# A change to a kernel

A Trainium2 kernel in raw Bass. Each change is traced through the code before it is run; then its result is given, and at the end why.

## The inputs

From the reference program:

~~~python
kernel_name = 'mk_gnn_preln_d4_gnn_r8_d6eeb2'
~~~

The reference program's inputs, by name, type and shape:

~~~text
x: float32 [1250, 512]
src: int32 [21250]
dst: int32 [21250]
edge_attr_128: float32 [21250, 128]
edge_weight: float32 [21250]
edge_weight1: float32 [21250, 1]
L0_gnn_W_self: float32 [512, 512]
L0_gnn_W_neigh: float32 [512, 512]
L0_gnn_bias: float32 [512]
L0_gnn_gamma: float32 [512]
L0_gnn_beta: float32 [512]
L1_gnn_W1: float32 [512, 256]
L1_gnn_b1: float32 [256]
L1_gnn_W2: float32 [256, 512]
L1_gnn_b2: float32 [512]
L2_gnn_W1: float32 [512, 640]
L2_gnn_b1: float32 [512]
L2_gnn_W2: float32 [512, 512]
L2_gnn_b2: float32 [512]
L2_gnn_W_ih: float32 [1536, 512]
L2_gnn_W_hh: float32 [1536, 512]
L2_gnn_b_ih: float32 [1536]
L2_gnn_b_hh: float32 [1536]
L2_gnn_gamma: float32 [512]
L2_gnn_beta: float32 [512]
L2_gnn_run_mean: float32 [512]
L2_gnn_run_var: float32 [512]
L3_gnn_W: float32 [512, 512]
L3_gnn_b: float32 [512]
~~~

## The kernel

This version passes the check below. Parts that the changes do not touch are left out, as marked.

~~~python
from contextlib import ExitStack
import numpy as np
import concourse.bass as bass
from concourse import mybir
F32 = mybir.dt.float32
I32 = mybir.dt.int32
F32R = mybir.dt.float32r
BF16 = mybir.dt.bfloat16
ALU = mybir.AluOpType
ACT = mybir.ActivationFunctionType
AX_X = mybir.AxisListType.X
P = 128
N = 1250
E = 21250
D = 512
DH = 256
DE = 128
NT = -(-N // P)
KT = D // P
LAST = N - (NT - 1) * P
JV = E // P
REST = E - JV * P
COL = 8
J = -(-(JV + 1) // COL) * COL
PAIR = 2 * P
CELLS = NT * NT
CELL_CHUNKS = (E + CELLS * (P - 1)) // P
CELL_CHUNKS = -(-CELL_CHUNKS // 8) * 8
DST_PAIRS = -(-((E + NT * (PAIR - 1)) // PAIR) // 4) * 4
DST_CHUNKS = 2 * DST_PAIRS
AW = CELLS * P
SPARE = 2
SPAN = 512 // (CELLS + 1)
SPANS = -(-J // SPAN)
EW = DE + 4
LN_EPS = 1e-5
BN_EPS = 1e-5
GROUP = 8
TURN = 8
def at_least(eng, semaphore, value):
    if not isinstance(value, int) or value > 0:
        eng.wait_ge(semaphore, value)
def numbered(names):
    return {name: n for n, name in enumerate(names)}
def build_gnn(nc, x_in, src_in, dst_in, attr_in, w_in, w1_in, w_self, w_neigh, b0, gamma0, beta0,
              w1_1, b1_1, w2_1, b2_1, w1_2, b1_2, w2_2, b2_2, w_ih, w_hh, b_ih, b_hh,
              gamma2, beta2, mean2, var2, w_3, b_3, out):
    cell_rows = nc.dram_tensor("cell_rows", (P * (CELL_CHUNKS + SPARE), 4), F32, kind="Internal").ap()
    dst_rows = nc.dram_tensor("dst_rows", (P * (DST_CHUNKS + SPARE), EW), F32, kind="Internal").ap()
    p_rows = nc.dram_tensor("p_rows", (NT * P, D), F32, kind="Internal").ap()
    stored_blocks = ["w1h", "hh0", "hh1", "hh2", "w3"]
    wt_names = stored_blocks + ["m0", "m1", "m2"]
    wt_dram = {n: nc.dram_tensor("wt_" + n, (P, KT * D), F32, kind="Internal").ap() for n in wt_names}
    c_dram = [nc.dram_tensor(f"c{k}", (P, D), F32, kind="Internal").ap() for k in range(3)]
    z_dram = nc.dram_tensor("z", (P, NT * D), F32, kind="Internal").ap()
    ys_dram = nc.dram_tensor("ys", (P, NT * D), F32, kind="Internal").ap()
    adj3_dram = nc.dram_tensor("adj3", (P, AW), F32, kind="Internal").ap()
    w1e_dram = nc.dram_tensor("wt_w1e", (P, D), F32, kind="Internal").ap()
    with ExitStack() as ctx:
        def sb(name, shape, dt=F32):
            return ctx.enter_context(nc.sbuf_tensor(name, shape, dt))
        def sem(name):
            return ctx.enter_context(nc.semaphore(name))
        def sb_under(name, shape, dt):
            with nc.sbuf_tensor(name, shape, dt) as tensor:
                return tensor
# ... lines 67 to 72 left out
        arena = sb("arena", [P, 2 * AW + 3 * NT * D])
# ... lines 74 to 81 left out
        tiles = sb("tiles", [P, 4, D])
        vec = sb("vec", [P, 3, D])
        free = sb("free", [P, 2 * D + 2 * P])
        cellm = free[:, 0:CELL_CHUNKS * 4].rearrange("p (c w) -> p c w", c=CELL_CHUNKS)
        pay1 = sb("pay1", [P, J, 4])
# ... lines 87 to 97 left out
        deg = sb("deg", [P, 2 * NT])
        invc = sb("invc", [P, NT])
        dinv = sb("dinv", [P, NT])
        dmask = sb("dmask", [P, NT])
        tabf = sb("tabf", [P, 4])
        places_at = sb("places_at", [1, CELL_CHUNKS + DST_PAIRS], I32)
        cell_at = places_at[:, 0:CELL_CHUNKS]
        dst_at = places_at[:, CELL_CHUNKS:]
        gidx = sb("gidx", [P, 2 * SPAN], I32)
        cring = tiles[:, 3, 0:2 * SPAN * 4].rearrange("p (a c w) -> p a c w", a=2, c=SPAN)
        pb = [ctx.enter_context(nc.psum_tensor(f"pb{n}", [P, 512], F32)) for n in range(8)]
        adj3 = adj.rearrange("p (m c d) -> p m c d", m=2, c=CELLS)
        wst = g[:, 0:2 * KT * 640].rearrange("p (b k f) -> p b k f", b=2, k=KT)
        B1 = CELLS + 1
        B2 = NT + 1
        O_PARTS = [0, 9, 18, 27, SPANS]
        BATCHES = [0, 2, 6, 14, 24, SPANS]
        scur = [0]
        def sort_part(words, dt=F32):
            a = adj[:, scur[0]:scur[0] + words]
            scur[0] += words
            return a if dt is F32 else a.bitcast(dt)
        oh1 = sort_part(B1 * J // 2, BF16).rearrange("p (j b) -> p j b", j=J)
        picked = sort_part(2 * SPAN * B1).rearrange("p (a j b) -> p a j b", a=2, j=SPAN)
        row_of = sort_part(SPANS * P // 2, BF16).rearrange("p (g m) -> p g m", g=SPANS)
        later = sort_part((P + SPANS) // 2 + 1, BF16)
# ... lines 124 to 133 left out
        def temp(words, dt=F32):
            a = xf[:, cursor[0]:cursor[0] + words]
            cursor[0] += words
            return a if dt is F32 else a.bitcast(dt)
# ... lines 138 to 151 left out
        before = temp(B1)
# ... lines 153 to 161 left out
        assert cursor[0] <= NT * D
        assert GROUP * P + GROUP // 2 * 3 * P <= arena.shape[1] - 3 * AW
        spare = arena[:, 3 * AW:]
        ohs = spare[:, 0:GROUP * P].rearrange("p (c s) -> p c s", c=GROUP)
        ohd_a = spare[:, GROUP * P:(GROUP + 12) * P].rearrange("p (c m d) -> p c m d", c=4, m=3)
        ohd_b = tiles[:].rearrange("p b f -> p (b f)")[:, 0:12 * P].rearrange("p (c m d) -> p c m d", c=4, m=3)
        deg_parts = spare[:, 0:2 * NT * P].rearrange("p (m t d) -> p m t d", m=2, t=NT)
        def ohd(k, n):
            return ohd_a[:, k:k + n] if k < 4 else ohd_b[:, k - 4:k - 4 + n]
        hf = h.rearrange("p t d -> p (t d)")
        w2_raw = hf[:, 0:KT * D].rearrange("p (k f) -> p k f", k=KT)
        m_out = hf[:, KT * D:2 * KT * D].rearrange("p (k f) -> p k f", k=KT)
        b2_wide = hf[:, 2 * KT * D:2 * KT * D + D].rearrange("p (k f) -> p k f", k=KT)
        c_out = hf[:, 2 * KT * D + D:2 * KT * D + 2 * D]
        b2_col = vec[:, 0, 0:KT]
        early = adj[:, 0:6 * D].rearrange("p (b f) -> p b f", b=6)
        he, ye = early[:, 0:4], early[:, 4:6]
        y0 = tiles[:, 2:4]
        hT = tiles[:, 0:2].rearrange("p b (k n) -> p b k n", k=KT)
        g1 = g[:, 0:NT * DH].rearrange("p (t f) -> p t f", t=NT)
        x1 = g[:, NT * DH:2 * NT * DH].rearrange("p (t f) -> p t f", t=NT)
        a1 = tiles[:, 2, :].rearrange("p (b f) -> p b f", b=2)
        a1T = tiles[:, 3, :].rearrange("p (b k n) -> p b k n", b=2, k=2)
        y1 = tiles[:, 0:2]
        w1_sb = ws[:, 1].rearrange("p k f -> p (k f)")[:, 0:KT * DH].rearrange("p (k f) -> p k f", k=KT)
        w2_sb = ws[:, 1].rearrange("p k f -> p (k f)")[:, KT * DH:KT * DH + 2 * D].rearrange("p (k f) -> p k f", k=2)
# ... lines 188 to 191 left out
        def adj_part(words):
            a = adj[:, acur[0]:acur[0] + words]
            acur[0] += words
            return a
# ... lines 196 to 229 left out
        step = sem("step")
# ... lines 231 to 234 left out
        x1_ready = sem("x1_ready")
        square_ready, root_ready = sem("square_ready"), sem("root_ready")
        sums_clear = sem("sums_clear")
        for_act, act_read = sem("for_act"), sem("act_read")
        for_dve, dve_read = sem("for_dve"), sem("dve_read")
        pool_passed = sem("pool_passed")
        c_scattered = [[sem(f"c_scattered{a}_{k}") for k in range(SPAN)] for a in range(2)]
        cells_indexed, edges_indexed = sem("cells_indexed"), sem("edges_indexed")
        cells_loaded = sem("cells_loaded")
        e_loaded = [sem(f"e_loaded{k}") for k in range(2)]
        e_ready = sem("e_ready")
        e_scattered = [sem(f"e_scattered{k}") for k in range(COL)]
        x_free = sem("x_free")
        src_distance, src_hot = sem("src_distance"), sem("src_hot")
        dst_hot, weighted = sem("dst_hot"), sem("weighted")
        block_done, block_added = sem("block_done"), sem("block_added")
        adj3_stored = [sem(f"adj3_stored{k}") for k in range(4)]
        adj3_loaded = [sem(f"adj3_loaded{k}") for k in range(2)]
        deg_ready = sem("deg_ready")
        w2_loaded, m_stored = sem("w2_loaded"), sem("m_stored")
        b2_loaded, b2_ready = sem("b2_loaded"), sem("b2_ready")
        xe_loaded = [sem(f"xe_loaded{k}") for k in range(NT)]
# ... lines 257 to 285 left out
        DINV_AFTER = 5
# ... lines 287 to 301 left out
        A = numbered(act_jobs)
        dve_jobs = ["before", "total"] + [("slot", g) for g in range(SPANS)] + ["prefix2", "tables"] + [("ys", t) for t in range(NT)]
        def sums_then(a, y):
            order = [(a, 0), (a, 1)]
            for t in range(NT):
                order += ([(a, t + 2)] if t + 2 < NT else []) + [(y, t)]
            return order
# ... lines 309 to 314 left out
        V = numbered(dve_jobs)
# ... lines 316 to 319 left out
        ROOT = numbered(root_jobs)
# ... lines 321 to 324 left out
        def act_bank(job):
            return pb[A[job] % 4]
        def dve_bank(job):
            return pb[4 + V[job] % 4]
        def e_bank(k):
            return pb[(2, 3, 6, 7)[k % 4]]
        block = ctx.enter_context(nc.Block())
        def store_weights(sp, n):
            sp.wait_ge(act_read, wj[n])
            if n == 0:
                sp.dma_start(w1e_dram, tiles[:, 0]).then_inc(wt_stored[0], 16)
            sp.dma_start(wt_dram[blocks[n][0]], ws[:, n % 2].rearrange("p k f -> p (k f)")).then_inc(wt_stored[n % 2], 16)
        @block.sync
        def _(sp):
            def column(dst, src1d, done):
                sp.dma_start(dst[:, 0:JV], src1d[0:JV * P].rearrange("(p j) -> p j", j=JV)).then_inc(done, 16)
                sp.dma_start(dst[0:REST, JV:JV + 1], src1d[JV * P:E].rearrange("(p j) -> p j", j=1)).then_inc(done, 16)
            sp.wait_ge(const_ready, 1)
            column(srci, src_in, ends_loaded)
            column(dsti, dst_in, ends_loaded)
            column(wt_t, w_in, edges_loaded)
            column(w1t_t, w1_in.rearrange("e a -> (e a)"), edges_loaded)
            sp.wait_ge(zero_ready, 1)
            zc = (CELL_CHUNKS + SPARE) * 4
            sp.dma_start(cell_rows.rearrange("(p c) w -> p (c w)", p=P), h.rearrange("p t d -> p (t d)")[:, 0:zc]).then_inc(cells_zeroed, 16)
            for k in range(KT):
                sp.dma_start(b2_col[:, k:k + 1], b2_2[k * P:(k + 1) * P].rearrange("(p a) -> p a", a=1)).then_inc(b2_loaded, 16)
            zd = (DST_CHUNKS + SPARE) * EW
            part = zd // 6
            dz = dst_rows.rearrange("(p c) w -> p (c w)", p=P)
            for k in range(6):
                sp.dma_start(dz[:, k * part:(k + 1) * part], h.rearrange("p t d -> p (t d)")[:, 0:part]).then_inc(zeroed, 16)
            for n, (name, third) in enumerate(blocks):
                if n >= 2:
                    sp.wait_ge(for_act, wj[n - 2])
                wide = DE + D if name == "w1h" else D
                raw = raw_src[name]
                sp.dma_start(wst[:, n % 2, :, 0:wide],
# ... lines 363 to 368 left out
                if blocks[n - 2][0][0:2] == "ih":
                    gate = blocks[n - 2][1]
                    sp.wait_ge(act_read, A[("c", gate)] + 1)
                    sp.dma_start(wt_dram[f"m{gate}"], m_out.rearrange("p k f -> p (k f)")).then_inc(m_stored, 16)
                    sp.dma_start(c_dram[gate], c_out).then_inc(m_stored, 16)
            sp.wait_ge(b2_ready, 1)
            for k, v in enumerate((b0, gamma0, beta0)):
# ... lines 376 to 387 left out
                    sp.dma_start(ys_dram[:, (t - 2) * D:(t - 1) * D], ye[:, t % 2]).then_inc(ye_stored[t % 2], 16)
            sp.wait_ge(for_dve, V[("ys", NT - 1)] + 1)
            for k in range(4):
                sp.wait_ge(he_stored[k], 16 * ((NT + 3 - k) // 4))
            sp.dma_start(ws[:].rearrange("p b k f -> p (b k f)"), z_dram[:, 0:2 * KT * D]).then_inc(z_loaded[0], 16)
            for a in range(2):
                for k in range(SPAN):
                    full = a == 0 or k < J - SPAN * (SPANS - 1)
                    sp.wait_ge(c_scattered[a][k], 16 * (SPANS // 2 - (not full)))
            sp.dma_start(free[:, 0:CELL_CHUNKS * 4],
                         cell_rows.rearrange("(p c) w -> p (c w)", p=P)[:, 0:CELL_CHUNKS * 4]).then_inc(cells_loaded, 16)
            edge_v = attr_in[0:JV * P, :].rearrange("(p j) f -> p j f", j=JV)
            for q in range(2):
                sp.dma_start(ering[:, 4 * q:4 * q + 4, 0:DE], edge_v[:, 4 * q:4 * q + 4, :]).then_inc(e_loaded[q], 16)
            sp.wait_ge(block_added, CELL_CHUNKS)
            edges3 = [0, NT * D, (NT + 2 * KT) * D, 2 * NT * D, AW]
            def store3(k):
                part3 = slice(edges3[k], edges3[k + 1])
                sp.dma_start(adj3_dram[:, part3], matrices[:, 2, part3]).then_inc(adj3_stored[k], 16)
            store3(2)
            store3(0)
            sp.wait_ge(adj3_stored[2], 16)
            sp.dma_start(hf[:, 2 * KT * D:], z_dram[:, 2 * KT * D:]).then_inc(z_loaded[1], 16)
            store3(3)
            store3(1)
# ... lines 413 to 418 left out
            def edge_turn(i, last):
                for q in range(2):
                    for k in range(4 * q, 4 * q + 4):
                        sp.wait_ge(e_scattered[k], 16 * i)
                    if not last or q == 0:
                        sp.dma_start(ering[:, 4 * q:4 * q + 4, 0:DE],
                                     edge_v[:, bass.ds(COL * i + 4 * q, 4), :]).then_inc(e_loaded[q], 16)
                    else:
                        k = JV - COL * i
                        sp.dma_start(ering[:, 4:k, 0:DE], edge_v[:, COL * i + 4:JV, :]).then_inc(e_loaded[q], 16)
                        sp.dma_start(ering[0:REST, k, 0:DE], attr_in[JV * P:E, :]).then_inc(e_loaded[q], 16)
            edge_turn(1, False)
            sp.wait_ge(x_free, 2)
# ... lines 432 to 437 left out
            sp.wait_ge(wt_stored[1], 16 * 2)
            sp.wait_ge(m_stored, 16 * 6)
            sp.wait_ge(for_dve, V[("a1", NT - 1)] + 1)
            sp.dma_start(b1_v, b1_2.rearrange("(a f) -> a f", a=1).to_broadcast([P, D])).then_inc(b1_loaded, 16)
# ... lines 442 to 451 left out
            def rows_turn(i):
                for q in range(2):
                    at_least(sp, turned, GROUP * i + 4 * q - 4)
                    at_least(sp, g_ready, 4 * i + 2 * q - 2)
                    at_least(sp, hot_ready, GROUP * i + 4 * q - 4)
                    sp.dma_start(erow[:, 4 * q:4 * q + 4], edge_t[:, bass.ds(GROUP * i + 4 * q, 4), :]).then_inc(erow_landed[q], 16)
            for t in range(NT):
# ... lines 459 to 462 left out
                sp.wait_ge(dve_read, V[("p2", t)] + 1)
                sp.dma_start(p_rows[t * P:(t + 1) * P, :], tiles[:, 2 + t % 2]).then_inc(p_stored[t % 2], 16)
            gru_names = ["m0", "m1", "m2", "hh0", "hh1", "hh2"]
            for i, name in enumerate(gru_names):
# ... lines 467 to 477 left out
            def load_adj3(t):
                sp.dma_start(adj_part3[:, t % 2], adj3_dram.rearrange("p (t s d) -> p t s d", t=NT, s=NT)[:, t]
                             ).then_inc(adj3_loaded[t % 2], 16)
# ... lines 481 to 485 left out
            for t in range(NT):
                n = P if t + 1 < NT else LAST
                sp.wait_ge(x_done, t + 1)
                sp.dma_start(out[t * P:t * P + n, :], xs[0:n, t]).then_inc(stored, 16)
            sp.wait_ge(stored, 16 * NT)
        @block.gpsimd
        def _(pool):
            def passed():
                pool.sem_inc(pool_passed, 1)
            nc.gpsimd.memset(srci, 0)
            nc.gpsimd.memset(dsti, NT * P)
            nc.gpsimd.memset(wt_t, 0.0)
            nc.gpsimd.memset(w1t_t, 0.0).then_inc(const_ready, 1)
            nc.gpsimd.iota(iob_f, [[1, J]], base=0, channel_multiplier=0,
                           allow_small_or_imprecise_dtypes=True)
            nc.gpsimd.iota(pidx, [[P, 3]], base=0, channel_multiplier=1,
                           allow_small_or_imprecise_dtypes=True).then_inc(iota_ready, 1)
            nc.gpsimd.memset(ident[:], 1.0).then_inc(const_ready, 1)
            nc.gpsimd.memset(tri, 1.0).then_inc(const_ready, 1)
            pool.wait_ge(const_ready, 3)
            nc.gpsimd.affine_select(out=ident[:], in_=ident[:], compare_op=ALU.is_equal, fill=0.0, base=0,
                                    pattern=[[1, P]], channel_multiplier=-1).then_inc(const_ready, 1)
            nc.gpsimd.affine_select(out=tri, in_=tri, compare_op=ALU.is_gt, fill=0.0, base=0,
                                    pattern=[[1, P]], channel_multiplier=-1).then_inc(const_ready, 1)
            nc.gpsimd.iota(iota1[:], [[1, P]], base=1, channel_multiplier=0,
                           allow_small_or_imprecise_dtypes=True).then_inc(const_ready, 1)
            nc.gpsimd.memset(onesq, 1.0).then_inc(const_ready, 1)
            nc.gpsimd.memset(ones[:], 1.0).then_inc(const_ready, 1)
            pool.wait_ge(cells_zeroed, 16)
            passed()
            pool.wait_ge(weights_copied, 1)
            passed()
            def index_span(i, a, n=SPAN):
                for k in range(n):
                    at_least(pool, c_scattered[a][k], 16 * i)
                passed()
                c = bass.ds(SPAN * (2 * i + a), n)
                nc.gpsimd.tensor_copy(cring[:, a, 0:n], pay1[:, c, :])
                nc.gpsimd.tensor_copy(gidx[:, SPAN * a:SPAN * a + n], idx1[:, c]).then_inc(cells_indexed, 1)
            def scatter_span(i, a, prepare_next, n=SPAN):
                pool.wait_ge(cells_indexed, 2 * i + a + 1)
                passed()
                for k in range(n):
                    if k == 3 and prepare_next:
                        prepare_next()
                    nc.gpsimd.indirect_dma_start(cell_rows[:, :], bass.IndirectOffsetOnAxis(gidx[:, SPAN * a + k:SPAN * a + k + 1], 0),
                                                 cring[:, a, k], None).then_inc(c_scattered[a][k], 16)
            rest = J - SPAN * (SPANS - 1)
            for n in range(len(BATCHES) - 1):
                first, last = BATCHES[n] // 2, BATCHES[n + 1] // 2 - 1
                final = n == len(BATCHES) - 2
                pool.wait_ge(order_ready[0], n + 1)
                passed()
                index_span(first, 0)
                if last > first:
                    with pool.Fori(first, last) as i:
                        scatter_span(i, 0, lambda: index_span(i, 1))
                        scatter_span(i, 1, lambda: index_span(i + 1, 0))
                scatter_span(last, 0, lambda: index_span(last, 1, rest if final else SPAN))
                scatter_span(last, 1, None, rest if final else SPAN)
            pool.wait_ge(cells_loaded, 16)
            def weights_turn(i):
                for q in range(TURN // 2):
                    pool.wait_ge(dst_hot, TURN // 2 * i + q + 1)
                    passed()
                    hot = ohd(2 * q, 2)
                    nc.gpsimd.tensor_tensor(hot[:, :, 1:3], hot[:, :, 0:1].to_broadcast([P, 2, 2, P]),
                                            cellm[:, bass.ds(TURN * i + 2 * q, 2), 2:4].unsqueeze(3).to_broadcast([P, 2, 2, P]),
                                            ALU.mult).then_inc(weighted, 1)
            weights_turn(0)
            with pool.Fori(1, CELL_CHUNKS // TURN) as i:
                weights_turn(i)
            pool.wait_ge(order_ready[1], 1)
            passed()
            pool.wait_ge(zeroed, 16 * 6)
            turns = J // COL
            nc.gpsimd.memset(ering[:, :, DE + 2:EW], 0.0).then_inc(e_ready, 1)
            def prepare_edges(i, q):
                for k in range(4 * q, 4 * q + 4):
                    at_least(pool, e_scattered[k], 16 * i)
                passed()
                c = bass.ds(COL * i + 4 * q, 4)
                nc.gpsimd.tensor_copy(ering[:, 4 * q:4 * q + 4, DE:DE + 2], pay2[:, c, :]).then_inc(e_ready, 1)
                nc.gpsimd.tensor_copy(gidx[:, 4 * q:4 * q + 4], idx2[:, c]).then_inc(edges_indexed, 1)
            def scatter_edges(i, q, prepare_next, last=False):
                pool.wait_ge(e_loaded[q], 16 * i + (32 if last and q else 16))
                passed()
                pool.wait_ge(e_ready, 2 * i + q + 2)
                passed()
                pool.wait_ge(edges_indexed, 2 * i + q + 1)
                passed()
                for k in range(4 * q, 4 * q + 4):
                    if k == 4 * q + 3 and prepare_next:
                        prepare_next()
                    nc.gpsimd.indirect_dma_start(dst_rows[:, :], bass.IndirectOffsetOnAxis(gidx[:, k:k + 1], 0),
                                                 ering[:, k, :], None).then_inc(e_scattered[k], 16)
# ... lines 582 to 588 left out
            scatter_edges(turns - 1, 1, None, True)
            pool.wait_ge(h_ready, 2 * NT)
            nc.gpsimd.memset(g, 0.0).then_inc(sums_clear, 1)
            for k in range(2):
                pool.wait_ge(p_stored[k], 16 * (NT // 2))
            def gather_turn(i):
                for q in range(4):
                    at_least(pool, summed, GROUP * i + 2 * q - 6)
                    pool.wait_ge(erow_landed[q // 2], 16 * i + 16)
                    passed()
                    nc.gpsimd.tensor_copy(gidx[:, 2 * q:2 * q + 2], erow_i[:, 2 * q:2 * q + 2, DE]).then_inc(g_ready, 1)
                    pool.wait_ge(g_ready, 4 * i + q + 1)
                    passed()
                    for k in (2 * q, 2 * q + 1):
                        nc.gpsimd.indirect_dma_start(rows[:, k, :], None, p_rows[:, :],
                                                     bass.IndirectOffsetOnAxis(gidx[:, k:k + 1], 0)).then_inc(g_landed[k], 16)
# ... lines 605 to 608 left out
        def _(act):
            def copy_job(job, dst, src=None):
                act.wait_ge(for_act, A[job] + 1)
                b = act_bank(job)
                nc.scalar.copy(dst, b[:, 0:src] if src else b[:]).then_inc(act_read, 1)
            act.wait_ge(edges_loaded, 16 * 4)
            nc.scalar.copy(pay1[:, :, 2], wt_t)
            nc.scalar.copy(pay1[:, :, 3], w1t_t).then_inc(weights_copied, 1)
            for n in range(len(blocks)):
                m = n - 2
# ... lines 619 to 626 left out
                if blocks[n][0][0:2] == "ih":
                    gate = blocks[n][1]
                    if gate:
                        act.wait_ge(m_stored, 32 * gate)
                    for k in range(KT):
                        copy_job(("m", gate, k), m_out[:, k])
                    copy_job(("c", gate), c_out)
            def flat(t4):
                return t4.rearrange("p k n -> p (k n)")
            def one_hot_sources():
                def turn(i):
                    for q in range(TURN // 2):
                        at_least(act, block_done, TURN * i + 2 * q - 6)
                        for k in (2 * q, 2 * q + 1):
                            ins = nc.scalar.activation(ohs[:, k], iota1[:], ACT.Abs,
                                                       bias=cellm[:, bass.ds(TURN * i + k, 1), 0:1].rearrange("p a w -> p (a w)"))
                        ins.then_inc(src_distance, 1)
                        act.wait_ge(src_distance, TURN // 2 * i + q + 1)
                        two = ohs[:, 2 * q:2 * q + 2].rearrange("p c s -> p (c s)")
                        nc.scalar.activation(two, two, ACT.Relu, bias=1.0, scale=-1.0).then_inc(src_hot, 1)
                turn(0)
                with act.Fori(1, CELL_CHUNKS // TURN) as i:
                    turn(i)
            def root(job, ap):
                act.wait_ge(square_ready, ROOT[job] + 1)
                nc.scalar.activation(ap, ap, ACT.Sqrt).then_inc(root_ready, 1)
            act.wait_ge(wt_stored[0], 32)
            root(("he", 0), one_rstd[:])
            root(("he", 1), one_rstd[:])
            for t in range(NT):
                if t >= 2:
                    act.wait_ge(for_dve, V[("ys", t - 2)] + 1)
                copy_job(("hsT", t), flat(hT[:, t % 2]))
                if t + 2 < NT:
                    root(("he", t + 2), one_rstd[:])
                if t:
                    copy_job(("zs", t - 1), he[:, (t - 1) % 4])
            copy_job(("zs", NT - 1), he[:, (NT - 1) % 4])
            act.wait_ge(cells_loaded, 16)
            act.wait_ge(for_act, wj[len(blocks) - 1])
            one_hot_sources()
            copy_job("deg0", deg[:, 0:NT], NT)
            def load_ys(t):
                nc.scalar.dma_start(y0[:, t % 2], ys_dram[:, t * D:(t + 1) * D]).then_inc(ys_loaded[t % 2], 16)
            load_ys(0)
            load_ys(1)
            for t in range(NT):
                if t == DINV_AFTER:
# ... lines 675 to 707 left out
            def turned1(t):
                if t >= 2:
                    act.wait_ge(for_dve, V[("y1", t - 2)] + 1)
                copy_job(("a1T", t), flat(a1T[:, t % 2]), DH)
# ... lines 712 to 727 left out
            def turned_copy(c, k):
                act.wait_ge(turned, c + 1)
                at_least(act, edge_mm, c - 3)
                nc.scalar.copy(erowT[:, k % 4], pb[k % 2][:, 0:P]).then_inc(turned_read, 1)
            def relu(c, k):
                act.wait_ge(msg_added, c + 1)
                at_least(act, summed, c - 3)
                nc.scalar.activation(high[:, k % 4], rows[:, k % GROUP], ACT.Relu).then_inc(high_ready, 1)
            def hot(c, k):
                act.wait_ge(turned, c + 1)
                nc.scalar.activation(hot_far[:, k % 2], iota1[:], ACT.Abs, bias=erow[:, k % GROUP, DE + 1:DE + 2]).then_inc(hot_distance, 1)
                at_least(act, summed, c - 3)
                act.wait_ge(hot_distance, c + 1)
                nc.scalar.activation(hot_dst[:, k % 4], hot_far[:, k % 2], ACT.Relu, bias=1.0, scale=-1.0).then_inc(hot_ready, 1)
# ... lines 742 to 745 left out
            def turn(i, last):
                for k in range(GROUP):
                    c = GROUP * i + k
                    if not last or k < GROUP - 3:
                        turned_copy(c + 3, k + 3)
                    if not last or k < GROUP - 1:
                        hot(c + 1, k + 1)
                        relu(c + 1, k + 1)
# ... lines 754 to 758 left out
            def copies(t):
                if t >= 2:
                    act.wait_ge(for_dve, V[("in", t - 2)] + 1)
                copy_job(("r2T", t), r2T[t % 2])
                copy_job(("hgT", t), hgT[t % 2])
            def high_matrix(t):
                act.wait_ge(adj3_loaded[t % 2], 16 * (t // 2 + 1))
                if t >= 2:
                    act.wait_ge(for_dve, V[("agg3", t - 2)] + 1)
                nc.scalar.copy(a3[:, t % 2, 0], adj_part3[:, t % 2]).then_inc(high3, 1)
            def high_rows(k):
                act.wait_ge(h_ready, 2 * NT + k + 1)
                nc.scalar.copy(h3[:, 0, k], h[:, k]).then_inc(high3, 1)
# ... lines 772 to 791 left out
            def turned3(t):
                if t >= 2:
                    act.wait_ge(for_dve, V[("y3", t - 2)] + 1)
                copy_job(("agg3T", t), flat(hT[:, t % 2]))
# ... lines 796 to 801 left out
        def _(pe):
            def to_act(job):
                at_least(pe, act_read, A[job] - 3)
                return act_bank(job)
            def to_dve(job):
                at_least(pe, dve_read, V[job] - 3)
                return dve_bank(job)
            def turn_tile(job, tile):
                b = to_act(job)
                k = tile.shape[-1] // P
                for q in range(k):
                    ins = nc.tensor.transpose(b[:, q * P:(q + 1) * P], tile[:, q * P:(q + 1) * P], ident[:])
                ins.then_inc(for_act, 1)
            def sort_products(job, cols):
                b = to_dve(job)
                nc.tensor.matmul(b[:, 0:cols], tri, ptot[:, 0:cols], start=True, stop=True)
                nc.tensor.matmul(b[:, 128:128 + cols], onesq, ptot[:, 0:cols], start=True, stop=True).then_inc(for_dve, 1)
            def linear(job, parts, wide):
                b, done = (to_dve(job), for_dve) if job in V else (to_act(job), for_act)
                n = sum(x.shape[1] for x, _ in parts)
                m = 0
                for x, w in parts:
                    for k in range(x.shape[1]):
                        ins = nc.tensor.matmul(b[:, 0:wide], x[:, k], w[:, k], start=m == 0, stop=m == n - 1)
                        m += 1
                ins.then_inc(done, 1)
            def turn_weights(n):
                pe.wait_ge(raw_loaded[n % 2], 16 * (n // 2 + 1))
                for k in range(5 if n == 0 else KT):
                    b = to_act(("w", n, k))
                    f = (k * P) % 640
                    for o in range(KT):
                        ins = nc.tensor.transpose(b[:, o * P:(o + 1) * P], wst[:, n % 2, o, f:f + P], ident[:])
                    ins.then_inc(for_act, 1)
            def columns(g):
                return min(SPAN, J - SPAN * g)
            def hot_span(g, n):
                return oh1[:, SPAN * g:SPAN * g + n].rearrange("p j b -> p (j b)")
            def count_span(g):
                n = columns(g) * B1
                for job, left in (("before", later[:, SPANS - 1 - g:SPANS - 1 - g + P]), ("total", ones_b)):
                    ins = nc.tensor.matmul(dve_bank(job)[:, 0:n], left, hot_span(g, columns(g)), start=g == 0, stop=g == SPANS - 1)
                    if g == SPANS - 1:
                        ins.then_inc(for_dve, 1)
            def rank_span(g):
                b = to_dve(("slot", g))
                n = columns(g)
                nc.tensor.matmul(b[:, 0:n * B1], below, hot_span(g, n), start=True, stop=False)
                for k in range(1, n):
                    nc.tensor.matmul(b[:, k * B1:n * B1], ones_b, hot_span(g, n - k), start=False, stop=False)
                for part in (base_hi, base_lo):
                    ins = nc.tensor.matmul(b[:, 0:n * B1], row_of[:, g], part.unsqueeze(1).to_broadcast([P, n, B1]),
                                           start=False, stop=part is base_lo)
                ins.then_inc(for_dve, 1)
# ... lines 856 to 888 left out
            def build_blocks():
                def turn(i):
                    for k in range(TURN):
                        at_least(pe, block_added, TURN * i + k - 3)
                        if k % 2 == 0:
                            pe.wait_ge(src_hot, TURN // 2 * i + k // 2 + 1)
                            pe.wait_ge(weighted, TURN // 2 * i + k // 2 + 1)
                        nc.tensor.matmul(pb[k % 4][:, 0:3 * P], ohs[:, k], ohd(k, 1).rearrange("p a m d -> p (a m d)"),
                                         start=True, stop=True).then_inc(block_done, 1)
                turn(0)
                with pe.Fori(1, CELL_CHUNKS // TURN) as i:
                    turn(i)
# ... lines 901 to 910 left out
            def matrix(m, t):
                return adj3[:, m, t * NT:(t + 1) * NT]
            def sum_neighbours(job, blocks_of, rows_of, wide):
                b = to_dve(job)
                for s in range(NT):
                    ins = nc.tensor.matmul(b[:, 0:wide], blocks_of[:, s], rows_of[:, s, 0:wide],
                                           start=s == 0, stop=s == NT - 1)
                ins.then_inc(for_dve, 1)
            def sum0(t, tiles_of):
                b = to_dve(("y0", t))
                for s in tiles_of:
                    ins = nc.tensor.matmul(b[:], matrix(0, t)[:, s], ws[:, s // KT, s % KT] if s < 2 * KT else h[:, s],
                                           start=s == 0, stop=s == NT - 1)
                if tiles_of[-1] == NT - 1:
                    ins.then_inc(for_dve, 1)
            def degrees(m):
                pe.wait_ge(deg_ready, m + 1)
                b = to_act(f"deg{m}")
                for t in range(NT):
                    ins = nc.tensor.matmul(b[:, t:t + 1], deg_parts[:, m, t], ones[:], start=True, stop=True)
                ins.then_inc(for_act, 1)
            pe.wait_ge(block_added, CELL_CHUNKS)
            pe.wait_ge(z_loaded[0], 16)
            for t in range(2):
# ... lines 935 to 960 left out
            def turn1(t):
                pe.wait_ge(dve_read, V[("a1", t)] + 1)
                turn_tile(("a1T", t), a1[:, t % 2])
# ... lines 964 to 982 left out
            def t_edges(i, k):
                c = GROUP * i + k
                pe.wait_ge(erow_landed[k // 4], 16 * i + 16)
                at_least(pe, turned_read, c - 1)
                nc.tensor.transpose(pb[k % 2][:, 0:P], erow[:, k, 0:DE], ident[:]).then_inc(turned, 1)
            def m_edges(i, k):
                c = GROUP * i + k
                pe.wait_ge(turned_read, c + 1)
                at_least(pe, msg_added, c - 3)
                nc.tensor.matmul(e_bank(k)[:], erowT[:, k % 4], w1e_sb, start=True, stop=True).then_inc(edge_mm, 1)
            def s_edges(i, k):
                c = GROUP * i + k
                pe.wait_ge(msg_ready, c + 1)
                pe.wait_ge(hot_ready, c + 1)
                if k % 2 == 0:
                    at_least(pe, sums_added, GROUP // 2 * i + k // 2 - 1)
                sums, hot = pb[4 + (k // 2) % 2][:], hot_dst[:, k % 4]
                nc.tensor.matmul(sums, hot, high[:, k % 4], start=k % 2 == 0, stop=False)
                nc.tensor.matmul(sums, hot, low_part[:, k % 4], start=False, stop=k % 2 == 1).then_inc(summed, 1)
# ... lines 1002 to 1005 left out
            def turn(i, first, last):
                for k in range(GROUP):
                    if not last or k < GROUP - 3:
                        t_edges(i + (k + 3) // GROUP, (k + 3) % GROUP)
                    if not last or k < GROUP - 2:
                        m_edges(i + (k + 2) // GROUP, (k + 2) % GROUP)
                    if not (first and k == 0):
                        s_edges(i if k else i - 1, (k - 1) % GROUP)
# ... lines 1014 to 1021 left out
            def blocks4(tile):
                return tile.rearrange("p (k n) -> p k n", k=KT)
            def turns2(t):
                turn_tile(("r2T", t), r2[:, t])
                turn_tile(("hgT", t), h[:, t])
# ... lines 1027 to 1037 left out
            def sum_neighbours3(t):
                b = to_dve(("agg3", t))
                pe.wait_ge(low3, A_LOW3[t])
                for k in range(NT):
                    if t == 0:
                        pe.wait_ge(low3, k + 2)
                    for left, right in ((0, 0), (0, 1), (1, 0)):
                        ins = nc.tensor.matmul(b[:], a3[:, t % 2, left, k], h3[:, right, k], start=k == 0 and left + right == 0,
                                               stop=k == NT - 1 and left == 1)
                ins.then_inc(for_dve, 1)
            def turn3(t):
                pe.wait_ge(dve_read, V[("agg3", t)] + 1)
                turn_tile(("agg3T", t), tiles[:, 2 + t % 2])
# ... lines 1051 to 1060 left out
        @block.vector
        def _(dve):
            chain = [0]
            def link(ins):
                chain[0] += 1
                ins.then_inc(step, 1)
                dve.wait_ge(step, chain[0])
            vts, vtt, vstt = nc.vector.tensor_scalar, nc.vector.tensor_tensor, nc.vector.scalar_tensor_tensor
            hz = h.rearrange("p t d -> p (t d)")
            zc = (CELL_CHUNKS + SPARE) * 4
            nc.vector.memset(hz[:, 0:zc], 0.0)
            nc.vector.memset(hz[:, zc:], 0.0).then_inc(zero_ready, 1)
            nc.vector.memset(ones_b, 1.0)
            dve.wait_ge(iota_ready, 1)
            nc.vector.tensor_copy(iob, iob_f[:, 0:104])
            vts(below, iob_f[:, 0:P], pidx[:, 0:1], None, ALU.is_gt)
            vts(later[:, 0:SPANS + P], iob_f[:, 0:SPANS + P], float(SPANS), None, ALU.is_ge)
            link(vts(row_of, iob_f[:, 0:SPANS].unsqueeze(2).to_broadcast([P, SPANS, P]), pidx[:, 0:1], None, ALU.is_equal))
            dve.sem_inc(sort_const, 1)
# ... lines 1080 to 1085 left out
            for q in range(len(O_PARTS) - 1):
                c = slice(SPAN * O_PARTS[q], min(SPAN * O_PARTS[q + 1], J))
                n = c.stop - c.start
                vtt(oh1[:, c], iob[:, 0:B1].unsqueeze(1).to_broadcast([P, n, B1]),
# ... lines 1090 to 1097 left out
            def whole(b):
                return b[:, 0:SPAN * B1].rearrange("p (j b) -> p b j", j=SPAN)
            dve.wait_ge(for_dve, V["before"] + 1)
            nc.vector.tensor_reduce(before, whole(dve_bank("before")), AX_X, ALU.add).then_inc(dve_read, 1)
# ... lines 1102 to 1117 left out
            for n in range(len(BATCHES) - 1):
                c = slice(SPAN * BATCHES[n], min(SPAN * BATCHES[n + 1], J))
                for span in range(BATCHES[n], BATCHES[n + 1]):
                    k = min(SPAN, J - SPAN * span)
                    dve.wait_ge(for_dve, V[("slot", span)] + 1)
                    vtt(picked[:, span % 2, 0:k], dve_bank(("slot", span))[:, 0:k * B1].rearrange("p (j b) -> p j b", j=k),
                        oh1[:, SPAN * span:SPAN * span + k], ALU.mult).then_inc(dve_read, 1)
                    dve.wait_ge(dve_read, V[("slot", span)] + 1)
                    link(nc.vector.tensor_reduce(sum_a[:, SPAN * span:SPAN * span + k], picked[:, span % 2, 0:k], AX_X, ALU.add))
# ... lines 1127 to 1194 left out
            dve.wait_ge(dve_read, V["tables"] + 1)
            def inverse_root(job, ap, square):
                square.then_inc(square_ready, 1)
                dve.wait_ge(root_ready, ROOT[job] + 1)
                link(nc.vector.reciprocal(ap, ap))
            def layernorm(job, dst, src):
                link(nc.vector.bn_stats(stats[:], src))
                link(nc.vector.bn_aggr(one_mv[:], stats[:]))
                inverse_root(job, one_rstd[:], vts(one_rstd[:], one_mv[:, 1:2], LN_EPS, None, ALU.add))
                link(vts(dst, src, one_mv[:, 0:1], one_rstd[:], ALU.subtract, ALU.mult))
            def read(job, emit):
                dve.wait_ge(for_dve, V[job] + 1)
                emit(dve_bank(job)).then_inc(dve_read, 1)
                dve.wait_ge(dve_read, V[job] + 1)
            dve.wait_ge(vec_loaded, 48)
            def norm0(t):
                if t >= 4:
                    dve.wait_ge(he_stored[t % 4], 16 * (t // 4))
                    dve.wait_ge(for_act, A[("hsT", t - 4)] + 1)
                dve.wait_ge(xe_loaded[t], 16)
                layernorm(("he", t), he[:, t % 4], xs[:, t])
                vts(he[:, t % 4], he[:, t % 4], 0.0, None, ALU.max).then_inc(he_ready, 1)
# ... lines 1217 to 1222 left out
                    dve.wait_ge(ye_stored[t % 2], 16 * (t // 2))
                read(("ys", t), lambda b: vtt(ye[:, t % 2], b[:], vec[:, 0], ALU.add))
            dve.wait_ge(for_act, A[("hsT", NT - 1)] + 1)
            dve.wait_ge(m_stored, 16 * 6)
            for k in range(4):
                dve.wait_ge(he_stored[k], 16 * ((NT + 3 - k) // 4))
            for k in range(2):
                dve.wait_ge(ye_stored[k], 16 * (NT // 2))
            nc.vector.memset(adj[:, 0:6 * D], 0.0)
            link(nc.vector.memset(arena[:, 2 * AW:3 * AW], 0.0))
            def hots(i, q):
                at_least(dve, block_done, TURN * i + 2 * q - 6)
                vtt(ohd(2 * q, 2)[:, :, 0], iota1[:].unsqueeze(1).to_broadcast([P, 2, P]),
                    cellm[:, bass.ds(TURN * i + 2 * q, 2), 1:2].to_broadcast([P, 2, P]), ALU.is_equal).then_inc(dst_hot, 1)
            def table_values(table, last):
                _, values = nc.values_load_multi_w_load_instructions(
                    table, engines=[mybir.EngineType.DVE], min_val=0, max_val=last,
                    skip_runtime_bounds_check_because="the table's entries are counts, cut to the last place by a minimum")
                return values
            def add_block(i, k, at):
                n = TURN * i + k
                dve.wait_ge(block_done, n + 1)
                at_least(dve, block_added, n)
                cell = matrices[:, :, bass.ds(at, P)]
                vtt(cell, pb[k % 4][:, 0:3 * P].rearrange("p (m d) -> p m d", m=3), cell, ALU.add).then_inc(block_added, 1)
            def turn(i, last):
                at = table_values(cell_at[0:1, bass.ds(TURN * i, TURN)], (CELLS - 1) * P)
                for q in range(TURN // 2):
                    add_block(i, 2 * q, at[2 * q])
                    if not last or q < TURN // 2 - 3:
                        hots(i + (q + 3) // 4, (q + 3) % 4)
                    add_block(i, 2 * q + 1, at[2 * q + 1])
            dve.wait_ge(cells_loaded, 16)
            dve.wait_ge(wt_stored[0], 32)
            turns = CELL_CHUNKS // TURN
            for q in range(3):
                hots(0, q)
            turn(0, False)
            with dve.Fori(1, turns - 1) as i:
                turn(i, False)
            turn(turns - 1, True)
            dve.wait_ge(block_added, CELL_CHUNKS)
            def degree(m, t):
                return nc.vector.tensor_reduce(deg_parts[:, m, t], adj3[:, m, t * NT:(t + 1) * NT].rearrange("p s d -> p d s"),
                                               AX_X, ALU.add)
# ... lines 1268 to 1314 left out
            def sum1(t):
                if t >= 2:
                    dve.wait_ge(for_act, A[("a1T", t - 2)] + 1)
                read(("a1", t), lambda b: vtt(a1[:, t % 2], b[:, 0:DH], x1[:, t], ALU.add))
# ... lines 1319 to 1339 left out
            def message(i, k):
                dve.wait_ge(edge_mm, GROUP * i + k + 1)
                dve.wait_ge(g_landed[k], 16 * i + 16)
                vtt(rows[:, k], e_bank(k)[:], rows[:, k], ALU.add).then_inc(msg_added, 1)
            def low(i, k):
                dve.wait_ge(high_ready, GROUP * i + k + 1)
                vstt(low_part[:, k % 4], rows[:, k], 0.0, high[:, k % 4].bitcast(F32), ALU.max, ALU.subtract).then_inc(msg_ready, 1)
            def add_sums(i, q):
                n = GROUP // 2 * i + q
                at = dve.value_load(dst_at[0:1, bass.ds(n, 1)], min_val=0, max_val=(NT - 1) * D)
                dve.wait_ge(summed, 2 * n + 2)
                at_least(dve, sums_added, n)
                tile = g[:, bass.ds(at, D)]
                vtt(tile, pb[4 + q % 2][:], tile, ALU.add).then_inc(sums_added, 1)
            def turn(i, first, last):
                for k in range(GROUP):
                    if not last or k < GROUP - 2:
                        message(i + (k + 2) // GROUP, (k + 2) % GROUP)
                    if not last or k < GROUP - 1:
                        low(i + (k + 1) // GROUP, (k + 1) % GROUP)
                    if k % 2 == 0 and not (first and k == 0):
                        add_sums(i if k else i - 1, (k // 2 - 1) % 4)
# ... lines 1362 to 1376 left out
            def low_matrix(t):
                dve.wait_ge(high3, A_LOW3[t])
                vtt(a3[:, t % 2, 1], adj_part3[:, t % 2], a3[:, t % 2, 0].bitcast(F32), ALU.subtract).then_inc(low3, 1)
            def low_rows(k):
                dve.wait_ge(high3, k + 2)
                vtt(h3[:, 1, k], h[:, k], h3[:, 0, k].bitcast(F32), ALU.subtract).then_inc(low3, 1)
# ... lines 1383 to 1413 left out
            def sum3(t):
                if t >= 2:
                    dve.wait_ge(for_act, A[("agg3T", t - 2)] + 1)
                read(("agg3", t), lambda b: nc.vector.tensor_copy(tiles[:, 2 + t % 2], b[:]))
# ... lines 1418 to 1430 left out
_INS = ["x", "src", "dst", "edge_attr_128", "edge_weight", "edge_weight1", "L0_gnn_W_self", "L0_gnn_W_neigh",
# ... lines 1432 to 1434 left out
def kernel(**inputs):
# ... lines 1436 to 1441 left out
    for name in _INS:
        a = _np.ascontiguousarray(inputs[name])
        arrays[f"in_{name}_dram"] = a
        args.append(nc.dram_tensor(f"in_{name}_dram", a.shape, _mybir.dt.from_np(a.dtype), kind="ExternalInput").ap())
    args.append(nc.dram_tensor("out_0_dram", (N, D), _mybir.dt.float32, kind="ExternalOutput").ap())
# ... lines 1447 to 1450 left out
~~~

## The check

Each version is built for the chip and then run in the instruction-level simulator with its race detector on. The run must end, and the outputs must be finite and agree with the reference within bounds. A version can fail by a data race, a semaphore race, a deadlock, NaN or inf, wrong values, a read of memory that it has not written, or a refusal by the build. The simulator fills memory that was never written with NaN and refuses most reads of bytes that still belong to an earlier tile.

## Change 1, to the kernel above

~~~diff
--- before.py
+++ after.py
@@ -32,7 +32,8 @@
 SPARE = 2
 SPAN = 512 // (CELLS + 1)
 SPANS = -(-J // SPAN)
-EW = DE + 4
+EW = DE + 16
+CW = 16
 LN_EPS = 1e-5
 BN_EPS = 1e-5
 GROUP = 8
@@ -45,7 +46,7 @@
 def build_gnn(nc, x_in, src_in, dst_in, attr_in, w_in, w1_in, w_self, w_neigh, b0, gamma0, beta0,
               w1_1, b1_1, w2_1, b2_1, w1_2, b1_2, w2_2, b2_2, w_ih, w_hh, b_ih, b_hh,
               gamma2, beta2, mean2, var2, w_3, b_3, out):
-    cell_rows = nc.dram_tensor("cell_rows", (P * (CELL_CHUNKS + SPARE), 4), F32, kind="Internal").ap()
+    cell_rows = nc.dram_tensor("cell_rows", (P * (CELL_CHUNKS + SPARE), CW), F32, kind="Internal").ap()
     dst_rows = nc.dram_tensor("dst_rows", (P * (DST_CHUNKS + SPARE), EW), F32, kind="Internal").ap()
     p_rows = nc.dram_tensor("p_rows", (NT * P, D), F32, kind="Internal").ap()
     stored_blocks = ["w1h", "hh0", "hh1", "hh2", "w3"]
@@ -104,7 +105,7 @@
         cell_at = places_at[:, 0:CELL_CHUNKS]
         dst_at = places_at[:, CELL_CHUNKS:]
         gidx = sb("gidx", [P, 2 * SPAN], I32)
-        cring = tiles[:, 3, 0:2 * SPAN * 4].rearrange("p (a c w) -> p a c w", a=2, c=SPAN)
+        cring = tiles[:, 3, 0:2 * SPAN * CW].rearrange("p (a c w) -> p a c w", a=2, c=SPAN)
         pb = [ctx.enter_context(nc.psum_tensor(f"pb{n}", [P, 512], F32)) for n in range(8)]
         adj3 = adj.rearrange("p (m c d) -> p m c d", m=2, c=CELLS)
         wst = g[:, 0:2 * KT * 640].rearrange("p (b k f) -> p b k f", b=2, k=KT)
@@ -174,6 +175,7 @@
         b2_wide = hf[:, 2 * KT * D:2 * KT * D + D].rearrange("p (k f) -> p k f", k=KT)
         c_out = hf[:, 2 * KT * D + D:2 * KT * D + 2 * D]
         b2_col = vec[:, 0, 0:KT]
+        cells_wide = hf[:, 0:CELL_CHUNKS * CW].rearrange("p (c w) -> p c w", c=CELL_CHUNKS)
         early = adj[:, 0:6 * D].rearrange("p (b f) -> p b f", b=6)
         he, ye = early[:, 0:4], early[:, 4:6]
         y0 = tiles[:, 2:4]
@@ -241,6 +243,8 @@
         c_scattered = [[sem(f"c_scattered{a}_{k}") for k in range(SPAN)] for a in range(2)]
         cells_indexed, edges_indexed = sem("cells_indexed"), sem("edges_indexed")
         cells_loaded = sem("cells_loaded")
+        cells_ready = sem("cells_ready")
+        cring_clear = sem("cring_clear")
         e_loaded = [sem(f"e_loaded{k}") for k in range(2)]
         e_ready = sem("e_ready")
         e_scattered = [sem(f"e_scattered{k}") for k in range(COL)]
@@ -345,7 +349,7 @@
             column(wt_t, w_in, edges_loaded)
             column(w1t_t, w1_in.rearrange("e a -> (e a)"), edges_loaded)
             sp.wait_ge(zero_ready, 1)
-            zc = (CELL_CHUNKS + SPARE) * 4
+            zc = (CELL_CHUNKS + SPARE) * CW
             sp.dma_start(cell_rows.rearrange("(p c) w -> p (c w)", p=P), h.rearrange("p t d -> p (t d)")[:, 0:zc]).then_inc(cells_zeroed, 16)
             for k in range(KT):
                 sp.dma_start(b2_col[:, k:k + 1], b2_2[k * P:(k + 1) * P].rearrange("(p a) -> p a", a=1)).then_inc(b2_loaded, 16)
@@ -394,8 +398,9 @@
                 for k in range(SPAN):
                     full = a == 0 or k < J - SPAN * (SPANS - 1)
                     sp.wait_ge(c_scattered[a][k], 16 * (SPANS // 2 - (not full)))
-            sp.dma_start(free[:, 0:CELL_CHUNKS * 4],
-                         cell_rows.rearrange("(p c) w -> p (c w)", p=P)[:, 0:CELL_CHUNKS * 4]).then_inc(cells_loaded, 16)
+            sp.wait_ge(m_stored, 16 * 6)
+            sp.dma_start(hf[:, 0:CELL_CHUNKS * CW],
+                         cell_rows.rearrange("(p c) w -> p (c w)", p=P)[:, 0:CELL_CHUNKS * CW]).then_inc(cells_loaded, 16)
             edge_v = attr_in[0:JV * P, :].rearrange("(p j) f -> p j f", j=JV)
             for q in range(2):
                 sp.dma_start(ering[:, 4 * q:4 * q + 4, 0:DE], edge_v[:, 4 * q:4 * q + 4, :]).then_inc(e_loaded[q], 16)
@@ -492,6 +497,7 @@
         def _(pool):
             def passed():
                 pool.sem_inc(pool_passed, 1)
+            nc.gpsimd.memset(cring, 0.0).then_inc(cring_clear, 1)
             nc.gpsimd.memset(srci, 0)
             nc.gpsimd.memset(dsti, NT * P)
             nc.gpsimd.memset(wt_t, 0.0)
@@ -513,6 +519,8 @@
             nc.gpsimd.memset(ones[:], 1.0).then_inc(const_ready, 1)
             pool.wait_ge(cells_zeroed, 16)
             passed()
+            pool.wait_ge(cring_clear, 1)
+            passed()
             pool.wait_ge(weights_copied, 1)
             passed()
             def index_span(i, a, n=SPAN):
@@ -520,7 +528,7 @@
                     at_least(pool, c_scattered[a][k], 16 * i)
                 passed()
                 c = bass.ds(SPAN * (2 * i + a), n)
-                nc.gpsimd.tensor_copy(cring[:, a, 0:n], pay1[:, c, :])
+                nc.gpsimd.tensor_copy(cring[:, a, 0:n, 0:4], pay1[:, c, :])
                 nc.gpsimd.tensor_copy(gidx[:, SPAN * a:SPAN * a + n], idx1[:, c]).then_inc(cells_indexed, 1)
             def scatter_span(i, a, prepare_next, n=SPAN):
                 pool.wait_ge(cells_indexed, 2 * i + a + 1)
@@ -543,7 +551,7 @@
                         scatter_span(i, 1, lambda: index_span(i + 1, 0))
                 scatter_span(last, 0, lambda: index_span(last, 1, rest if final else SPAN))
                 scatter_span(last, 1, None, rest if final else SPAN)
-            pool.wait_ge(cells_loaded, 16)
+            pool.wait_ge(cells_ready, 1)
             def weights_turn(i):
                 for q in range(TURN // 2):
                     pool.wait_ge(dst_hot, TURN // 2 * i + q + 1)
@@ -662,7 +670,7 @@
                 if t:
                     copy_job(("zs", t - 1), he[:, (t - 1) % 4])
             copy_job(("zs", NT - 1), he[:, (NT - 1) % 4])
-            act.wait_ge(cells_loaded, 16)
+            act.wait_ge(cells_ready, 1)
             act.wait_ge(for_act, wj[len(blocks) - 1])
             one_hot_sources()
             copy_job("deg0", deg[:, 0:NT], NT)
@@ -1067,7 +1075,7 @@
                 dve.wait_ge(step, chain[0])
             vts, vtt, vstt = nc.vector.tensor_scalar, nc.vector.tensor_tensor, nc.vector.scalar_tensor_tensor
             hz = h.rearrange("p t d -> p (t d)")
-            zc = (CELL_CHUNKS + SPARE) * 4
+            zc = (CELL_CHUNKS + SPARE) * CW
             nc.vector.memset(hz[:, 0:zc], 0.0)
             nc.vector.memset(hz[:, zc:], 0.0).then_inc(zero_ready, 1)
             nc.vector.memset(ones_b, 1.0)
@@ -1253,6 +1261,8 @@
                         hots(i + (q + 3) // 4, (q + 3) % 4)
                     add_block(i, 2 * q + 1, at[2 * q + 1])
             dve.wait_ge(cells_loaded, 16)
+            nc.vector.tensor_copy(cellm, cells_wide[:, :, 0:4]).then_inc(cells_ready, 1)
+            dve.wait_ge(cells_ready, 1)
             dve.wait_ge(wt_stored[0], 32)
             turns = CELL_CHUNKS // TURN
             for q in range(3):
~~~

### Trace

1. The diff, hunk by hunk.
- `EW` goes from 132 to 144 and `CW = 16` is new. `cell_rows` rows go from 4 to 16 words.
- `cring` takes 2*5*16 = 160 words of `tiles[:, 3]` instead of 40.
- `cells_wide` is a new view of `hf[:, 0:CELL_CHUNKS * CW]`.
- Two semaphores are new: `cells_ready` and `cring_clear`.
- Both `zc` values use `CW`.
- SP gains `sp.wait_ge(m_stored, 16 * 6)`, and the cell load lands in `hf` instead of `free`.
- Pool clears `cring`, waits for the clear, copies into words 0:4, and waits on `cells_ready`.
- ACT waits on `cells_ready` instead of `cells_loaded`.
- DVE copies `cells_wide[:, :, 0:4]` into `cellm` and waits on `cells_ready`.

2. Constants. NT = 10, KT = 4, J = 168, CELLS = 100, AW = 12800, SPAN = 5, SPANS = 34. CELL_CHUNKS is 33950 // 128 = 265, rounded up to 272. DST_CHUNKS = 184. `NT * D` is 5120 words.

3. Do the zeroing stores stay inside `h`? `zc` = 274 * 16 = 4384, below 5120, and `hz[:, zc:]` keeps 736 words. `zd` = 186 * 144 = 26784 and `part` = 4464, with 6 * 4464 = 26784 exactly. All of `dst_rows` is zeroed, and the bounds hold.

4. Those reads of `h` formerly ended at word 4092 and now end at 4464. `b2_wide` begins at `2 * KT * D` = 4096 and ends at 4608. Does its writer wait for `zeroed` and `cells_zeroed`? The write of `b2_wide` is in lines left out, so this overlap stays open and carries no weight.

5. `cring`. First trip: Pool clears 160 words, waits `cring_clear` >= 1, then copies `pay1` into words 0:4 of each 16-word row. The wait covers the write by other Pool cores. A middle trip waits `c_scattered[a][k]` >= 16*i before refilling the slot. The last span has rest = 168 - 165 = 3 columns. Words 4:16 stay zero, so no unwritten word is scattered. `ohd_b` ends at word 1536, which is where `tiles[:, 3]` begins, so it does not meet `cring`.

6. Edge rows. `memset(ering[:, :, DE + 2:EW])` covers words 130:144, the load covers 0:128 and the copy covers 128:130. All 144 words are written. The allocation of `ering` and several other buffers is left out, so no space total can be formed.

7. Can the new SP wait hang? `m_stored` reaches 3 gates * 2 stores * 16 = 96. The printed stores are issued by SP inside the earlier `blocks` loop. DVE also waits for 96 before it builds blocks, and SP's next wait after this region is `block_added`, so the stores must already be issued earlier. No cycle appears.

8. Can `cells_ready` hang? ACT reaches its wait after `copy_job(("zs", NT - 1), ...)`, so DVE's `he_stored` waits can be met beforehand. DVE then needs `cells_loaded`, whose DMA depends on neither Pool's nor ACT's new wait. Pool has issued all of its cell scatters by then. This chain terminates.

9. Is the DVE copy legal? Source and destination are SBUF fp32 [P, 272, 4] views, the source with row step 16. The source ends at 4352 words, inside 5120. `cells_ready` is waited by DVE before `hots`, and ACT and Pool wait for it too.

10. Which physical words does `hf` occupy, and who else writes them between the load and the copy? `arena` has `2 * AW + 3 * NT * D` = 25600 + 15360 words: two matrices plus three tensors of 5120. DVE zeroes the third matrix there by `link(nc.vector.memset(arena[:, 2 * AW:3 * AW], 0.0))`. The cuts of that third matrix are `edges3 = [0, NT * D, (NT + 2 * KT) * D, 2 * NT * D, AW]` = 0, 5120, 9216, 10240, 12800. SP stores part 2, words 9216:10240, then does `sp.wait_ge(adj3_stored[2], 16)` and loads `hf[:, 2 * KT * D:]`, which is `hf` words 4096:5120. That wait and these cuts place `hf` at third-matrix words 5120:10240. The alias line itself is left out, but sizes, cuts and wait agree. `cells_wide` is thus third-matrix words 5120:9472.

11. What orders the cell load against the memset? Before the load SP waits on `for_dve` for ("ys", 9), which PE raises, on `he_stored`, on all `c_scattered`, and on `m_stored` = 96. DVE waits `he_stored`, `ye_stored` and `m_stored` before the memset. None of SP's waits is raised by the memset or by anything after it. The memset's `link` raises `step`, which SP does not wait on in this stretch. DVE's `cells_loaded` wait stands after the memset, so it orders neither way. A DMA write of `hf[:, 0:4352]` and a DVE write of `arena[:, 25600:38400]` overlap with nothing between them. Before the change the load went to `free`, outside this range, so the missing order did not matter.

12. What happens on each schedule? If the load lands first, the memset wipes the cells, `cellm` is all zero and the one-hots are wrong. If the memset lands first, `cells_wide` is copied correctly, but the 4352 cell words remain in the third matrix. `add_block` then does `vtt(cell, pb..., cell, ALU.add)` over `matrices[:, :, bass.ds(at, P)]`, adding onto source and destination numbers left there. No line clears the words after the copy. Values are wrong either way.

13. The later `z` load into `hf[:, 4096:]` overlaps cell words 4096:4352, but SP waits `block_added` >= 272, long after the copy. That place closes.

14. Weighing. Widths, padding, waits and the new copy hold up. The choice of `hf` as landing buffer does not: the unordered pair in step 11 exists on every schedule, and the race detector meets it before any output is compared. Wrong values would be second. The forecast is a data race between the cell load and the third-matrix memset.

Verdict before the run: it fails with a data race (chance of passing: 4 in 100).

### Result

The version failed with a data race.

~~~text
RaceCondition: Single-core race (core 0)
WRITE(arena) without proper synchronization with prior op WRITE(arena) that updates cells_loaded to 16, but this WRITE only waited on cells_loaded >= 0. The prior op is SDMA packets on HWDGE queue of SP (qSPDynamicHW) engines 0,1,2,3,4,5,6,7,8,9,10,11,12,13,14,15 (#76 on engine 0).
Prior Instruction I-186 :  SP DMACopy wait:S[m_stored]>=96 out=[dt.float32@arena_set+30720:[[40960, 128], [1, 4352]]] in=[dt.float32@cell_rows_set:[[4384, 128], [1, 4352]]] queue=qSPDynamicHW mode=Copy oob_is_err=True cce_op=AluOpType.bypass single_packet=False ant_dge_precooked=True  update:S[cells_loaded]+=16
Current Instruction I-5795 : DVE Memset out=[dt.float32@arena_set+25600:[[40960, 128], [1, 12800]]] mode=Const constant=0  update:S[step]++1
~~~

## Trying a fix

Steps 10 to 12 found this. I-186 writes 4352 words from arena word 30720; I-5795 clears 12800 from 25600 without waiting on `cells_loaded`. A repair must keep that clear off the landed rows and zero their words only after `cellm` is copied, before `add_block`.

~~~diff
--- before.py
+++ after.py
@@ -1238,5 +1238,6 @@
                 dve.wait_ge(ye_stored[k], 16 * (NT // 2))
             nc.vector.memset(adj[:, 0:6 * D], 0.0)
-            link(nc.vector.memset(arena[:, 2 * AW:3 * AW], 0.0))
+            nc.vector.memset(arena[:, 2 * AW:2 * AW + NT * D], 0.0)
+            link(nc.vector.memset(arena[:, 2 * AW + NT * D + CELL_CHUNKS * CW:3 * AW], 0.0))
             def hots(i, q):
                 at_least(dve, block_done, TURN * i + 2 * q - 6)
@@ -1264,4 +1265,5 @@
             nc.vector.tensor_copy(cellm, cells_wide[:, :, 0:4]).then_inc(cells_ready, 1)
             dve.wait_ge(cells_ready, 1)
+            link(nc.vector.memset(hf[:, 0:CELL_CHUNKS * CW], 0.0))
             dve.wait_ge(wt_stored[0], 32)
             turns = CELL_CHUNKS // TURN
~~~

The early clears cover arena words 25600:30720 and 35072:38400, so neither meets the load. DVE clears 30720:35072 after waiting for `cells_loaded` and `cells_ready`, and `link` finishes that clear before blocks are added. The three ranges total 12800 words, and no new wait depends on another engine. The remaining risk is a fault further on, such as the wider `EW` rows in buffers whose allocation is left out. A pass is more likely than not. Chance of passing: 82 in 100.

The patched version passed the check.

The run confirms that the patched version ends with values in bounds and no race; it was not run on a chip. The patch cures the fault: the early clears go round the landing words, and DVE clears those only after `cells_ready`. The wide rows and the load into `hf` stay. It gives up only the single clear, which stood ahead of the copy but had no order against the load: the landed words are now zeroed after both. The sentence before the patch that a repair must keep the early clear off the landed rows is too strict. Moving the whole clear after the copy into `cellm` and before `add_block` would order it as well; that was not run. The two hunks were tested only together.

## Why change 1 failed

The rule that decides the case is that two writes of one region by different agents must be ordered, here by a wait between them. It rests on the race detector's message and on the Trainium skill's architecture page, which says that engines synchronize only through semaphores and that unsynced access to the same memory is a real hazard. Before the change the load went to `free[:, 0:CELL_CHUNKS * 4]`, outside the memset, so the late `dve.wait_ge(cells_loaded, 16)` was enough.

A chip would be harmed (not run). Load first loses the cells, and memset first leaves cell words in the sums.

The trace in hindsight. The forecast before the first run was right. Step 11 decided it, on step 10's placement of `hf` at third-matrix word 5120, and both hold. The message confirms that placement: 30720 - 25600 = 5120. Step 10 had inferred the alias from `edges3` and a wait because its line is left out. Step 4 left the `b2_wide` overlap open. The patched version keeps the wider zeroing stores, so its pass settles that doubt for the check only. Step 12's second fault, cell words left under the sums, was never reported. The patched version does not have it, since it clears the cell words of `hf` after the copy.

To carry over. When a DMA's landing buffer moves into an aliased region, list every other read and write of that region by word range, clears included. Check that each one that meets the landed words is ordered against the load, either before it or after it. Where later code needs those words to be zero, check that they are cleared after the last use of the landed data.
